# A change to a kernel

A Trainium2 kernel in raw Bass. Each change is traced through the code before it is run; then its result is given, and at the end why.

## The inputs

The reference program's inputs, by name, type and shape:

~~~text
L0_attn_x: float32 [8, 1024, 256]
L0_attn_ln_w: float32 [2, 256]
L0_attn_ln_b: float32 [2, 256]
L0_attn_in_proj_w: float32 [2, 1160, 256]
L0_attn_conv_w: float32 [2, 640, 4]
L0_attn_conv_b: float32 [2, 640]
L0_attn_dt_bias: float32 [2, 8]
L0_attn_A_log: float32 [2, 8]
L0_attn_D: float32 [2, 8]
L0_attn_rms_w: float32 [2, 512]
L0_attn_out_proj_w: float32 [2, 256, 512]
L0_ffn_qweights: int32 [6, 256, 256]
L0_ffn_scales: float32 [6, 256, 16]
L0_ffn_biases: float32 [6, 256]
L0_ffn_lora_a: float32 [6, 32, 256]
L0_ffn_lora_b: float32 [6, 256, 32]
L0_ffn_ln_gamma: float32 [3, 256]
L0_ffn_ln_beta: float32 [3, 256]
~~~

## The kernel

This version passes the check below. Parts that the changes do not touch are left out, as marked.

~~~python
from contextlib import ExitStack
import numpy as np
import concourse.bass as bass
from concourse import mybir
F32 = mybir.dt.float32
F32R = mybir.dt.float32r
BF16 = mybir.dt.bfloat16
I32 = mybir.dt.int32
ALU = mybir.AluOpType
ACT = mybir.ActivationFunctionType
P = 128
DM = 256
KD = DM // P
DI = 512
T = DI // P
NH = 8
HD = 64
# ... lines 18 to 21 left out
CHUNKS = LEN // P
NB = 4
GROUPS = SEQ // NB
ITEMS = CHUNKS * GROUPS
W = NB * P
HALO = TAPS - 1
EPS = 1e-5
QCONV = T + 1
PARTS = 3
ROWS = 64
BLOCKS = 3
RANK = 32
UNITS = 4
SLOTS = ITEMS * BLOCKS
# ... lines 36 to 38 left out
C_SEL = C_MASK + NH * P
# ... lines 40 to 43 left out
def constants():
# ... lines 45 to 49 left out
    for half in range(2):
        for dup in range(2):
            for part in range(PARTS):
                for h in range(NH):
                    row = ROWS * half + PARTS * NH * dup + NH * part + h
                    c[row, C_MASK + h * P:C_MASK + (h + 1) * P] = -1 if dup else 1
                    if not dup:
                        odd = h % 2
                        at = C_SEL + P * odd + HD * odd
                        c[row, at:at + HD] = 1
# ... lines 60 to 68 left out
def over_items(eng, step):
    for layer in range(LAYERS):
        for p in range(2):
            step(ITEMS * layer + p, layer, 0, p)
        with eng.Fori(0, CHUNKS - 2) as i:
            for p in range(2):
                step(2 * i + (ITEMS * layer + 2 + p), layer, i + 1, p)
        for p in range(2):
            step(ITEMS * layer + ITEMS - 2 + p, layer, CHUNKS - 1, p)
def follows(n, by):
    return not isinstance(n, int) or n + by < LAYERS * ITEMS
def layer_of(n, layer, by):
    return (n + by) // ITEMS if isinstance(n, int) else layer
def follows_any(n):
    return not isinstance(n, int) or n > 0
def starts_layer(n):
    return isinstance(n, int) and n % ITEMS == 0 and n < LAYERS * ITEMS
def ends_sequence(n):
    return isinstance(n, int) and n % ITEMS >= ITEMS - GROUPS
MOMENTS = ("sum2", "gap", "within", "gap2", "spread", "mean")
def moments(nc, dve, tiles, stats, mom, var, s_stats, s_mom, s_var, n, sign=1, ready=lambda b: None, factor=1.0, eps=EPS):
    for b in range(NB):
        ready(b)
        nc.vector.bn_stats(stats[:, b, :], tiles[b]).then_inc(s_stats, 1)
    combine(nc, dve, stats, mom, var, s_stats, s_mom, s_var, n, sign, factor, eps)
def combine(nc, dve, stats, mom, var, s_stats, s_mom, s_var, n, sign=1, factor=1.0, eps=EPS):
    at = {name: mom[:, i, :] for i, name in enumerate(MOMENTS)}
    dve.wait_ge(s_stats, NB * n + NB)
    nc.vector.tensor_tensor(at["gap"], stats[:, :, 1], stats[:, :, 4], ALU.subtract).then_inc(s_mom, 1)
    nc.vector.tensor_tensor(at["within"], stats[:, :, 2], stats[:, :, 5], ALU.add).then_inc(s_mom, 1)
    nc.vector.tensor_tensor(at["sum2"], stats[:, :, 1], stats[:, :, 4], ALU.add).then_inc(s_mom, 1)
    dve.wait_ge(s_mom, 6 * n + 1)
    nc.vector.tensor_tensor(at["gap2"], at["gap"], at["gap"], ALU.mult).then_inc(s_mom, 1)
    dve.wait_ge(s_mom, 6 * n + 4)
    nc.vector.scalar_tensor_tensor(at["spread"], at["gap2"], DM / 4.0, at["within"], ALU.mult, ALU.add).then_inc(s_mom, 1)
    nc.vector.tensor_scalar(at["mean"], at["sum2"], 0.5 * sign, None, ALU.mult).then_inc(s_mom, 1)
    dve.wait_ge(s_mom, 6 * n + 5)
    nc.vector.tensor_scalar(var, at["spread"], factor / DM, eps, ALU.mult, ALU.add).then_inc(s_var, 1)
# ... lines 107 to 111 left out
def mamba_layers(nc, x, h, out, w):
    with ExitStack() as ctx:
        def sb(name, shape, dt=F32):
            return ctx.enter_context(nc.sbuf_tensor(f"L_{name}", shape, dt))
        def bank(name):
            return ctx.enter_context(nc.psum_tensor(f"L_{name}", [P, 512], F32))
        def sem(name):
            return nc.alloc_semaphore(name=f"L_{name}")
# ... lines 120 to 126 left out
        def vector(layer, name, i=0, n=None):
            return vec[:, layer, V_AT[name] + i:V_AT[name] + (VECTORS[name] if n is None else i + n)]
# ... lines 129 to 136 left out
        hin = [sb(f"hin{p}", [P, NB, DM]) for p in range(2)]
        hres = [sb(f"hres{p}", [P, NB, DM]) for p in range(2)]
        var0, mean0, rstd0 = sb("var0", [P, NB]), [sb(f"mean0_{p}", [P, NB]) for p in range(2)], [sb(f"rstd0_{p}", [P, NB]) for p in range(2)]
        stats, mom, var, rstd, shift = sb("stats", [P, NB, 6]), sb("mom", [P, 6, NB]), sb("var", [P, NB]), sb("rstd", [P, NB]), sb("shift", [P, NB])
# ... lines 141 to 172 left out
        BIAS_AT = NB
        h_in = [sem(f"h_in{p}") for p in range(2)]
# ... lines 175 to 209 left out
        def _(sp):
            def load_in(n, layer, c, p):
                wait(sp, u_turned, KD * (n - 1))
                if layer > 0 and isinstance(n, int) and n < ITEMS + GROUPS + 1:
                    sp.wait_ge(stored, 16 * (n - ITEMS + 1))
                sp.dma_start(hin[p][:, :, :], item_tokens(src[layer], c, p)).then_inc(h_in[p], 16)
# ... lines 216 to 222 left out
            def step(n, layer, c, p):
# ... lines 224 to 229 left out
                if isinstance(n, int) and n == ITEMS:
                    sp.wait_ge(stored, 16 * ITEMS)
# ... lines 232 to 242 left out
            store(LAYERS * ITEMS - 1, LAYERS - 1, CHUNKS - 1, 1)
            sp.wait_ge(stored, 16 * LAYERS * ITEMS)
        @block.tensor
        def _(pe):
            def turn_u(n, p):
                pe.wait_ge(ln_done, n + 1)
                wait(pe, z_done, T * n)
                for kd in range(KD):
                    for b in range(NB):
                        last = nc.tensor.transpose(front[kd][:, b * P:(b + 1) * P], hin[p][:, b, kd * P:(kd + 1) * P], ident[:, :])
                    last.then_inc(u_turned, 1)
            def fold_bias(layer):
# ... lines 255 to 257 left out
                else:
                    pe.wait_ge(ss_done, ITEMS * layer - 1)
# ... lines 260 to 264 left out
                at = BIAS_AT + 2 * T + 1
                for kd in range(KD):
                    last = nc.tensor.matmul(ybank[1][:, at:at + NH], lnb_rows[:, kd, :], raw[:, kd, NPROJ - NH:NPROJ],
                                            start=kd == 0, stop=kd == KD - 1)
                last.then_inc(bias_summed, 1)
            def project_dt(n):
                if starts_layer(n):
                    pe.wait_ge(lo_ready, KD * (n // ITEMS + 1))
# ... lines 273 to 501 left out
            result(LAYERS * ITEMS - 1, LAYERS - 1, 1)
        @block.scalar
        def _(act):
            def norm(n, p):
                act.wait_ge(ln_shift, n + 1)
                for b in range(NB):
                    last = nc.scalar.activation(hin[p][:, b, :], hin[p][:, b, :], ACT.Identity, bias=shift[:, b:b + 1], scale=rstd[:, b:b + 1])
                last.then_inc(ln_done, 1)
            def round_u(n):
                for kd in range(KD):
# ... lines 512 to 514 left out
                    nc.scalar.activation(uhi[:, kd, :], front[kd][:, :], ACT.Copy).then_inc(u_hi, 1)
            def keep_dt(n):
# ... lines 517 to 520 left out
                nc.scalar.activation(dtT[0:NH, :], front[0][0:NH, :], ACT.Copy).then_inc(dt_kept, 1)
# ... lines 522 to 538 left out
            def keep_halo(n, g):
                act.wait_ge(x_raw, QCONV * n + QCONV)
                act.wait_ge(halo_set, n + 1)
                if isinstance(n, int) and n >= ITEMS and n % ITEMS < GROUPS:
                    act.wait_ge(halo_cleared, (n // ITEMS - 1) * GROUPS + g + 1)
                nc.scalar.activation(halo[g][:, :, :, :].rearrange("p q b i -> p (q b) i"),
                                     xpad[:, :, :, P:P + HALO].rearrange("p q b i -> p (q b) i"), ACT.Copy).then_inc(halo_kept, 1)
# ... lines 546 to 572 left out
            def keep_b(n):
                act.wait_ge(bt_turned, n + 1)
                wait(act, st_ready, 2 * n)
                nc.scalar.activation(bt[:, :, :], mix[1][:, :].rearrange("p (b c) -> p b c", b=NB)[:, :, 0:NS], ACT.Copy).then_inc(bt_done, 1)
# ... lines 577 to 582 left out
            def fold_weights(layer):
                act.wait_ge(raw_in, 16 * (layer + 1))
                wait(act, proj, N_PROJ * ITEMS * layer)
                for kd in range(KD):
                    nc.scalar.activation(whi[:, kd, :], raw[:, kd, :], ACT.Copy, scale=vector(layer, "ln_w", kd, 1)).then_inc(hi_ready, 1)
# ... lines 588 to 671 left out
        def _(pool):
# ... lines 673 to 675 left out
            def model_norm(n, p):
                wait(pool, res_normed, 2 * (n - 1))
                rsqrt(rstd0[p], var0, ln0_var, 2 * n + 1, ln0_rstd)
            def layer_norm(n):
                wait(pool, ln_done, n)
                rsqrt(rstd, var, ln_var, n, ln_rstd)
                pool.wait_ge(ln_rstd, n + 1)
                pool.wait_ge(ln_mom, 6 * n + 6)
                nc.gpsimd.tensor_tensor(shift[:, :], mom[:, 5, :], rstd[:, :], ALU.mult).then_inc(ln_shift, 1)
            def second_operands(n):
                pool.wait_ge(dops, 2 * n + 2)
                wait(pool, ec_ready, NB * n)
                nc.gpsimd.tensor_tensor(dmov[:, 1, :, :], dmovT[:, 1, :].unsqueeze(1).broadcast_to([P, NH, P]), mask[:, :, :],
                                        ALU.mult).then_inc(dmov2_done, 1)
            def add_squares(n, t):
                pool.wait_ge(y_sq, T * n + t + 1)
                wait(pool, sq_added, (T - 1) * n + t - 1)
                nc.gpsimd.tensor_tensor(sq[:, 0, :], sq[:, 0, :], sq[:, t, :], ALU.add).then_inc(sq_added, 1)
            def norm_residual(n, c, p):
# ... lines 695 to 699 left out
                nc.gpsimd.tensor_tensor(hres[p][:, :, :], hres[p][:, :, :], rstd0[p][:, :].unsqueeze(2).broadcast_to([P, NB, DM]),
                                        ALU.mult).then_inc(res_normed, 1)
            def gate(n, t):
                pool.wait_ge(y_skip, T * n + t + 1)
                pool.wait_ge(z_done, T * n + T)
                nc.gpsimd.tensor_tensor(yg[:, t, :], yg[:, t, :], sz[:, t, :], ALU.mult).then_inc(y_gated, 1)
            def first_tap(n, layer, p, i):
# ... lines 707 to 711 left out
                nc.gpsimd.tensor_tensor(xc[p][:, q, :].rearrange("p (b i) -> p b i", b=NB), xpad[:, q, :, 0:P],
                                        vector(layer, "conv_w", q * TAPS, 1).unsqueeze(2).broadcast_to([P, NB, P]), ALU.mult).then_inc(tap0, 1)
            def to_end(n, p, b):
# ... lines 715 to 718 left out
                nc.gpsimd.tensor_tensor(wx[:, b, :, :], dtx[:, b, :, :], decay[p][:, b, :].unsqueeze(2).broadcast_to([P, NH, HD]),
                                        ALU.mult).then_inc(wx_done, 1)
            def decay_state(n, p):
# ... lines 722 to 725 left out
                nc.gpsimd.tensor_tensor(sdec[:, :, :, :], state[p][:, :, :, :], sdecay[p][:, :, :].unsqueeze(3).broadcast_to([P, NB, T, HD]),
                                        ALU.mult).then_inc(sdec_done, 1)
# ... lines 728 to 778 left out
        def _(dve):
            def layer_moments(n, layer, c, p):
                dve.wait_ge(h_in[p], 16 * (CHUNKS * layer + c + 1))
                wait(dve, ln_shift, n)
                twice = dict(factor=1.0 + EPS, eps=EPS * EPS) if layer == 0 else {}
                moments(nc, dve, [hin[p][:, b, :] for b in range(NB)], stats, mom, var[:, :], ln_stats, ln_mom, ln_var, n, sign=-1, **twice)
                if layer == 0:
                    wait(dve, ln0_rstd, n)
                    wait(dve, res_normed, 2 * (n - 1))
                    nc.vector.tensor_scalar(mean0[p][:, :], mom[:, 0, :], 0.5, None, ALU.mult).then_inc(ln0_var, 1)
                    nc.vector.tensor_scalar(var0[:, :], mom[:, 4, :], 1.0 / DM, EPS, ALU.mult, ALU.add).then_inc(ln0_var, 1)
            def fold_rows(layer):
                dve.wait_ge(vec_in, 16)
                wait(dve, bias_summed, layer)
                for kd in range(KD):
                    nc.vector.tensor_scalar(lnb_rows[:, kd, :], ones[:, :], vector(layer, "ln_b", kd, 1), None, ALU.mult).then_inc(rows_ready, 1)
            def fold_weights(layer):
                for kd in range(KD):
                    dve.wait_ge(hi_ready, KD * layer + kd + 1)
                    nc.vector.scalar_tensor_tensor(wlo[:, kd, :], raw[:, kd, :], vector(layer, "ln_w", kd, 1), whi[:, kd, :].bitcast(F32),
                                                   ALU.mult, ALU.subtract).then_inc(lo_ready, 1)
            def keep_bias(layer):
# ... lines 801 to 803 left out
                nc.vector.tensor_tensor(cbias[:, layer, :], ybank[1][:, BIAS_AT + T:BIAS_AT + 2 * T + 1], now, ALU.mult).then_inc(cbias_scaled, 1)
                dve.wait_ge(cbias_scaled, layer + 1)
                nc.vector.tensor_tensor(cbias[:, layer, :], cbias[:, layer, :], vector(layer, "conv_b"), ALU.add)
                at = BIAS_AT + 2 * T + 1
                nc.vector.tensor_tensor(dtb[:, layer, :], ybank[1][:, at:at + NH], vector(layer, "dt_bias"), ALU.add).then_inc(bias_ready, 1)
            def fold_outputs(layer):
                dve.wait_ge(wo_in, 16 * LAYERS)
                for t in range(T):
                    last = nc.vector.tensor_scalar(wo[layer][:, t, :], wo[layer][:, t, :], vector(layer, "rms_w", t, 1), None, ALU.mult)
# ... lines 813 to 821 left out
            def bias_dt(n, layer):
# ... lines 823 to 825 left out
                nc.vector.tensor_tensor(dtraw[:, :, :], front[0][:, :].rearrange("p (b h) -> p b h", b=NB)[:, :, 0:NH],
                                        dtb[:, layer, :].unsqueeze(1).broadcast_to([P, NB, NH]), ALU.add).then_inc(dt_biased, 1)
            def finish_dt(n, layer, p):
                dve.wait_ge(dt_ln, n + 1)
                nc.vector.scalar_tensor_tensor(dtv[p][:, :, :], dtraw[:, :, :], 0.0, dtln[:, :, :], ALU.max, ALU.add).then_inc(dt_done, 1)
                dve.wait_ge(dt_done, n + 1)
                nc.vector.tensor_tensor(da[:, :, :], dtv[p][:, :, :], aneg[:, layer, :].unsqueeze(1).broadcast_to([P, NB, NH]),
                                        ALU.mult).then_inc(da_done, 1)
            def split_sums(n):
# ... lines 835 to 843 left out
                def beside(i):
                    at = (PARTS + i) * NB * NH
                    return front[0][:, at:at + NB * NH].rearrange("p (b h) -> p b h", b=NB)
# ... lines 847 to 857 left out
            def decay_operands(n):
# ... lines 859 to 861 left out
                for i, to in enumerate((dstat, dmovT)):
                    nc.vector.tensor_scalar(to[:, :, :].rearrange("p a j -> p (a j)"), turned, col[:, 2 * i:2 * i + 1], col[:, 2 * i + 1:2 * i + 2],
                                            ALU.mult, ALU.add).then_inc(dops, 1)
            def first_operands(n):
                dve.wait_ge(dops, 2 * n + 2)
                wait(dve, ec_ready, NB * n)
                nc.vector.tensor_tensor(dmov[:, 0, :, :], dmovT[:, 0, :].unsqueeze(1).broadcast_to([P, NH, P]), mask[:, :, :],
                                        ALU.mult).then_inc(dmov_done, 1)
# ... lines 870 to 876 left out
            def clear_halo(n, g):
                dve.wait_ge(halo_kept, n + 1)
                nc.vector.memset(halo[g][:, :, :, :], 0.0).then_inc(halo_cleared, 1)
                dve.wait_ge(halo_cleared, n // ITEMS * GROUPS + g + 1)
            def convolve(n, layer, p, i, step):
# ... lines 882 to 886 left out
                if step == 0:
                    dve.wait_ge(tap0, QCONV * n + i + 1)
                    nc.vector.scalar_tensor_tensor(acc, acc, weight(3), to, ALU.mult, ALU.add).then_inc(taps, 1)
                elif step == 1:
                    dve.wait_ge(taps, 3 * QCONV * n + 3 * i + 1)
                    nc.vector.scalar_tensor_tensor(acc, xpad[:, q, :, 1:1 + P], weight(1), acc, ALU.mult, ALU.add).then_inc(taps, 1)
                else:
                    dve.wait_ge(taps, 3 * QCONV * n + 3 * i + 2)
                    nc.vector.scalar_tensor_tensor(to, xpad[:, q, :, 2:2 + P], weight(2), acc, ALU.mult, ALU.add).then_inc(taps, 1)
            def mask_scores(n):
                dve.wait_ge(g_done, n + 1)
                nc.vector.tensor_tensor(gm[:, :, :], ybank[0][:, :].rearrange("p (b i) -> p b i", b=NB),
                                        tri[:, :].unsqueeze(1).broadcast_to([P, NB, P]), ALU.mult).then_inc(gm_done, 1)
            def weigh(n, q):
# ... lines 901 to 904 left out
                nc.vector.tensor_tensor(m[:, b, 4 * half:4 * half + 4, :], dbank[half][:, :].rearrange("p (h i) -> p h i", i=P),
                                        gm[:, b, :].unsqueeze(1).broadcast_to([P, NH // 2, P]), ALU.mult).then_inc(m_done, 1)
            def scale_x(n, p, b):
                dve.wait_ge(xt_done, NB * n + b + 1)
                nc.vector.tensor_tensor(dtx[:, b, :, :], mix[(b + 1) % 2][:, :].rearrange("p (h d) -> p h d", h=NH),
                                        dtv[p][:, b, :].unsqueeze(2).broadcast_to([P, NH, HD]), ALU.mult).then_inc(dtx_done, 1)
            def scale_c(n, b):
                dve.wait_ge(ec_exp, NB * n + b + 1)
                nc.vector.tensor_tensor(cs[:, b, :, :], mix[b % 2][:, :].rearrange("p (t i) -> p t i", t=T), cc[:, b * P:(b + 1) * P].unsqueeze(1).broadcast_to([P, T, P]),
                                        ALU.mult).then_inc(cs_done, 1)
            def skip(n, layer, p, t):
                dve.wait_ge(y_ready, T * n + t + 1)
                nc.vector.scalar_tensor_tensor(yg[:, t, :], xc[p][:, t, :], vector(layer, "D", t, 1), ybank[t % 2][:, :], ALU.mult, ALU.add).then_inc(y_skip, 1)
            def add_state(n, p, s):
# ... lines 919 to 925 left out
                nc.vector.tensor_tensor(state[p][:, 2 * s:2 * s + 2, :, :], mix[s][:, :].rearrange("p (b t d) -> p b t d", b=2, t=T),
                                        sdec[:, 2 * s:2 * s + 2, :, :], ALU.add).then_inc(state_done, 1)
            def mean_square(n):
                dve.wait_ge(ss_ready, n + 1)
                nc.vector.tensor_scalar(ssq[:, :], ybank[1][:, 0:NB], 1.0 / DI, EPS, ALU.mult, ALU.add).then_inc(ss_done, 1)
            def finish(n, layer, c, p, s):
# ... lines 932 to 938 left out
                for b in (2 * s, 2 * s + 1):
                    nc.vector.scalar_tensor_tensor(hres[p][:, b, :], mix[1 - s][:, (b % 2) * DM:(b % 2 + 1) * DM], rrms[:, b:b + 1],
                                                   hres[p][:, b, :], ALU.mult, ALU.add).then_inc(h_done, 1)
# ... lines 942 to 1056 left out
            nc.vector.tensor_scalar(aneg[:, :, :], aexp[:, :, :], -1.0, None, ALU.mult)
            front_part(0, 0)
            over_items(dve, step)
            finish(LAYERS * ITEMS - 1, LAYERS - 1, None, 1, 1)
def mlp(nc, h, x, out, w):
    with ExitStack() as keep:
        def sb(name, shape, dt=F32):
            return keep.enter_context(nc.sbuf_tensor(f"M_{name}", shape, dt))
        whi = sb("whi", [P, 2 * BLOCKS, KD, DM], F32R)
        wlo = sb("wlo", [P, 2 * BLOCKS, KD, DM], F32R)
        ident = sb("ident", [P, P])
        rowsel = sb("rowsel", [PARTS * 32, P], BF16)
        bias3 = sb("bias3", [PARTS * 32, BLOCKS, DM], BF16)
        bias = sb("bias", [P, BLOCKS, KD])
        gamma = sb("gamma", [P, BLOCKS, KD])
        beta = sb("beta", [P, BLOCKS, KD])
        power = sb("power", [P, NB])
        hin = [[sb(f"hin{u}_{p}", [P, NB, DM]) for p in range(2)] for u in range(UNITS)]
        xin = [sb(f"xin{u}", [P, NB, DM]) for u in range(UNITS)]
        h_in = [nc.alloc_semaphore(name=f"M_h_in{u}") for u in range(UNITS)]
        def load(sp, t):
            round_, u = divmod(t, UNITS)
            for to, of in ((hin[u][round_ % 2], h), (xin[u], x)):
                sp.dma_start(to[:, :, :], item_tokens(of, t // GROUPS, t % GROUPS)).then_inc(h_in[u], 16)
        prepare_mlp(nc, w, locals())
        mlp_items(nc, out, locals())
def prepare_mlp(nc, w, k):
# ... lines 1084 to 1086 left out
    N = 2 * BLOCKS
    with ExitStack() as ctx:
        def sb(name, shape, dt=F32):
            return ctx.enter_context(nc.sbuf_tensor(f"M_{name}", shape, dt))
        def sem(name):
            return nc.alloc_semaphore(name=f"M_{name}")
# ... lines 1093 to 1100 left out
        brow = sb("brow", [P, BLOCKS, DM])
        part = [sb(f"part{i}", [P, BLOCKS, DM], BF16) for i in range(PARTS)]
        rest = [sb(f"rest{i}", [P, BLOCKS, DM]) for i in range(PARTS - 1)]
# ... lines 1104 to 1107 left out
            sem(x) for x in ("loaded", "spreadout", "stepped", "scaled_done", "full_done", "hi_done", "lo_done"))
        split, prepared = sem("split"), sem("prepared")
        block = ctx.enter_context(nc.Block())
        loads = [
            (q[:, :, :, :], w["qweights"].rearrange("j (k p) o -> p j k o", p=P)),
            (scales[:, :, :], w["scales"].rearrange("j g o -> g j o")),
            (spread[:, :], w["spread"]),
            (la[:, :, :], w["lora_a"].rearrange("j r d -> r j d")),
            (lb[:, :, :], w["lora_b"].rearrange("j r o -> r j o")),
            (brow[:, :, :], w["biases"].rearrange("(m e) o -> e m o", e=2)[0].partition_broadcast(P)),
            (ident[:, :], w["constants"][:, C_IDENT:C_IDENT + P]),
            (rowself[:, :], w["rowsel"]),
            (gamma[:, :, :], w["gamma"].rearrange("m p k -> p m k")),
            (beta[:, :, :], w["beta"].rearrange("m p k -> p m k")),
        ]
        for m in range(BLOCKS):
            loads.append((bias[:, m, :], w["bias_columns"][2 * m + 1]))
        LOADED = 16 * len(loads)
        @block.sync
        def _(sp):
            for to, of in loads[0::2]:
                sp.dma_start(to, of).then_inc(loaded, 16)
            for t in range(UNITS):
                load(sp, t)
        @block.scalar
        def _(act):
            for to, of in loads[1::2]:
                act.dma_start(to, of).then_inc(loaded, 16)
            for j in range(N):
                act.wait_ge(full_done, j + 1)
                nc.scalar.activation(whi[:, j, :, :], full[:, j, :, :], ACT.Copy).then_inc(hi_done, 1)
        @block.tensor
        def _(pe):
            pe.wait_ge(loaded, LOADED)
            for j in range(N):
                wait(pe, full_done, j - 1)
                for kd in range(KD):
                    nc.tensor.matmul(scale_ps[j % 2][:, kd, :], spread[:, kd * P:(kd + 1) * P], scales[:, j, :], start=True, stop=True)
                    last = nc.tensor.matmul(lora_ps[j % 2][:, kd, :], la[:, j, kd * P:(kd + 1) * P], lb[:, j, :], start=True, stop=True)
                last.then_inc(spreadout, 1)
        @block.vector
        def _(dve):
            def low_part(j):
                dve.wait_ge(hi_done, j + 1)
                nc.vector.tensor_tensor(wlo[:, j, :, :], full[:, j, :, :], whi[:, j, :, :].bitcast(F32), ALU.subtract).then_inc(lo_done, 1)
            nc.vector.memset(power[:, :], -0.5)
            dve.wait_ge(loaded, LOADED)
            nc.vector.tensor_scalar(steps[:, :, :, :], q[:, :, :, :], 1.0 / 7.5, -1.0, ALU.mult, ALU.add).then_inc(stepped, 1)
            dve.wait_ge(stepped, 1)
            left = brow
            for i in range(PARTS):
                nc.vector.tensor_copy(part[i][:, :, :], left[:, :, :]).then_inc(split, 1)
                dve.wait_ge(split, 2 * i + 1)
                nc.vector.tensor_copy(bias3[32 * i:32 * i + 32, :, :], part[i][32 * i:32 * i + 32, :, :])
                if i < PARTS - 1:
                    nc.vector.tensor_tensor(rest[i][:, :, :], left[:, :, :], part[i][:, :, :], ALU.subtract).then_inc(split, 1)
                    dve.wait_ge(split, 2 * i + 2)
                    left = rest[i]
            nc.vector.tensor_copy(rowsel[:, :], rowself[:, :]).then_inc(prepared, 1)
            dve.wait_ge(prepared, 1)
            for j in range(N):
                dve.wait_ge(spreadout, j + 1)
                nc.vector.tensor_tensor(scaled[:, j % 2, :, :], steps[:, j, :, :], scale_ps[j % 2][:, :, :], ALU.mult).then_inc(scaled_done, 1)
                dve.wait_ge(scaled_done, j + 1)
                nc.vector.tensor_tensor(full[:, j, :, :], scaled[:, j % 2, :, :], lora_ps[j % 2][:, :, :], ALU.add).then_inc(full_done, 1)
                if j > 0:
                    low_part(j - 1)
            low_part(N - 1)
            dve.wait_ge(lo_done, N)
def mlp_items(nc, out, k):
    whi, wlo, ident, rowsel, bias3, bias, gamma, beta, power = (
        k[n] for n in ("whi", "wlo", "ident", "rowsel", "bias3", "bias", "gamma", "beta", "power"))
    hin, xin, h_in, load = (k[n] for n in ("hin", "xin", "h_in", "load"))
    with ExitStack() as ctx:
        def sb(name, shape, dt=F32):
            return [ctx.enter_context(nc.sbuf_tensor(f"M_{name}{u}", shape, dt)) for u in range(UNITS)]
        def sem(name):
            return nc.alloc_semaphore(name=f"M_{name}")
        normed = xin
        nrm, hT, g = sb("nrm", [P, NB, DM]), sb("hT", [P, KD, W]), sb("g", [P, KD, W])
# ... lines 1188 to 1201 stand in the diff
        stored = [sem(f"stored{u}") for u in range(UNITS)]
        LAST = BLOCKS - 1
        def block_of(n):
            return n % (UNITS * BLOCKS) // UNITS
        def item_of(n):
# ... lines 1207 to 1219 stand in the diff
                wait(sp, stored[u], 16 * (t // UNITS - 1))
                load(sp, t)
            def store(n):
                if not runs(n, LAST):
                    return
                t, u = item_of(n), n % UNITS
# ... lines 1226 to 1234 stand in the diff
                sp.wait_ge(stored[u], 16 * ITEMS // UNITS)
        @block.tensor
        def _(pe):
            def turn_in(n):
                if not runs(n, 0):
                    return
                t, u = item_of(n), n % UNITS
                pe.wait_ge(n0_done, t + 1)
                wait(pe, out_added, 2 * (t - UNITS + 1))
                for kd in range(KD):
                    for b in range(NB):
                        last = nc.tensor.transpose(lin[u][kd][:, b * P:(b + 1) * P], normed[u][:, b, kd * P:(kd + 1) * P], ident[:, :])
                    last.then_inc(in_turned, 1)
            def first_linear(n, half):
                if not runs(n):
                    return
                u, m = n % UNITS, block_of(n)
                if half == 0:
                    pe.wait_ge(h_lo, 2 * n + 2)
                for b in (2 * half, 2 * half + 1):
                    to = lin[u][half][:, (b % 2) * DM:(b % 2 + 1) * DM]
                    nc.tensor.matmul(to, rowsel[:, :], bias3[:, m, :], start=True, stop=False, skip_group_check=True)
                    passes = [(kd, a, ww) for kd in range(KD) for a, ww in ((ahi, whi), (ahi, wlo), (alo, whi))]
                    for j, (kd, a, ww) in enumerate(passes):
                        last = nc.tensor.matmul(to, a[u][:, kd, b * P:(b + 1) * P], ww[:, 2 * m, kd, :],
                                                start=False, stop=j == len(passes) - 1, skip_group_check=True)
                last.then_inc(first_done, 1)
            def turn_normed(n):
                if not runs(n):
                    return
                u = n % UNITS
                pe.wait_ge(b_normed, NB * n + NB)
                for kd in range(KD):
                    for b in range(NB):
                        last = nc.tensor.transpose(lin[u][kd][:, b * P:(b + 1) * P], nrm[u][:, b, kd * P:(kd + 1) * P], ident[:, :])
                    last.then_inc(b_turned, 1)
            def second_linear(n, o):
                if not runs(n):
                    return
                u, m = n % UNITS, block_of(n)
                if o == 0:
                    pe.wait_ge(g_lo, 2 * n + 2)
                passes = [(kd, ww, a) for kd in range(KD) for ww, a in ((whi, ahi), (wlo, ahi), (whi, alo))]
                for j, (kd, ww, a) in enumerate(passes):
                    last = nc.tensor.matmul(lin[u][o][:, :], ww[:, 2 * m + 1, kd, o * P:(o + 1) * P], a[u][:, kd, :],
                                            start=j == 0, stop=j == len(passes) - 1)
                last.then_inc(second_done, 1)
            def turn_out(n, half):
                if not runs(n, LAST):
                    return
                u = n % UNITS
                if half == 0:
                    pe.wait_ge(h_added, 2 * n + 2)
                for b in (2 * half, 2 * half + 1):
                    for kd in range(KD):
                        last = nc.tensor.transpose(lin[u][half][:, (b % 2) * DM + kd * P:(b % 2) * DM + (kd + 1) * P],
                                                   hT[u][:, kd, b * P:(b + 1) * P], ident[:, :])
                last.then_inc(out_turned, 1)
            def step(n):
                turn_in(n + 1)
                second_linear(n - 2, 0)
                turn_normed(n - 1)
                second_linear(n - 2, 1)
                first_linear(n + 1, 0)
                turn_out(n - 2, 0)
                turn_out(n - 2, 1)
                first_linear(n + 1, 1)
            for n in range(-8, SLOTS + 8):
                step(n)
        @block.scalar
        def _(act):
            def copy_in(n, kd):
                if not runs(n, 0):
                    return
                t, u = item_of(n), n % UNITS
                if kd == 0:
# ... lines 1311 to 1316 stand in the diff
                u = n % UNITS
                if b == 0:
                    act.wait_ge(b_shift, n + 1)
                nc.scalar.activation(nrm[u][:, b, :], lin[u][b // 2][:, (b % 2) * DM:(b % 2 + 1) * DM], ACT.Identity,
                                     bias=shift[u][:, b, :], scale=rstd[u][:, b, :]).then_inc(b_normed, 1)
            def gelu(n, kd):
                if not runs(n):
                    return
                u, m = n % UNITS, block_of(n)
                act.wait_ge(b_turned, 2 * n + kd + 1)
                nc.scalar.activation(g[u][:, kd, :], lin[u][kd][:, :], ACT.Gelu,
                                     bias=beta[:, m, kd:kd + 1], scale=gamma[:, m, kd:kd + 1]).then_inc(b_gelu, 1)
            def round_g(n, kd):
                if not runs(n):
                    return
                u = n % UNITS
                act.wait_ge(b_gelu, 2 * n + kd + 1)
                nc.scalar.activation(ahi[u][:, kd, :], g[u][:, kd, :], ACT.Copy).then_inc(g_hi, 1)
            def step(n):
                normalise(n - 2, 0)
# ... lines 1337 to 1344 stand in the diff
                round_g(n - 2, 1)
            for n in range(-8, SLOTS + 8):
# ... lines 1347 to 1356 stand in the diff
                if not runs(n):
                    return
                u = n % UNITS
# ... lines 1360 to 1367 stand in the diff
                u = n % UNITS
                pool.wait_ge(h_hi, 2 * n + kd + 1)
                nc.gpsimd.tensor_tensor(alo[u][:, kd, :], hT[u][:, kd, :], ahi[u][:, kd, :].bitcast(F32), ALU.subtract).then_inc(h_lo, 1)
            def rest_g(n, kd):
                if not runs(n):
                    return
                u = n % UNITS
                pool.wait_ge(g_hi, 2 * n + kd + 1)
                nc.gpsimd.tensor_tensor(alo[u][:, kd, :], g[u][:, kd, :], ahi[u][:, kd, :].bitcast(F32), ALU.subtract).then_inc(g_lo, 1)
            def step(n):
                rest_g(n - 2, 0)
# ... lines 1379 to 1427 stand in the diff
                u = n % UNITS
                if b % 2 == 0:
                    dve.wait_ge(first_done, 2 * n + b // 2 + 1)
                nc.vector.bn_stats(stats[u][:, b, :], lin[u][b // 2][:, (b % 2) * DM:(b % 2 + 1) * DM]).then_inc(b_stats, 1)
            def block_moments(n):
# ... lines 1433 to 1439 stand in the diff
                u, m = n % UNITS, block_of(n)
                dve.wait_ge(second_done, 2 * n + kd + 1)
                nc.vector.scalar_tensor_tensor(hT[u][:, kd, :], lin[u][kd][:, :], bias[:, m, kd:kd + 1], hT[u][:, kd, :],
                                               ALU.add, ALU.add).then_inc(h_added, 1)
            def add_out(n, j):
                if not runs(n, LAST):
                    return
                t, u = item_of(n), n % UNITS
                dve.wait_ge(out_turned, 2 * t + j + 1)
                nc.vector.tensor_tensor(held(n, u)[:, 2 * j:2 * j + 2, :], lin[u][j][:, :].rearrange("p (b d) -> p b d", b=2),
                                        held(n, u)[:, 2 * j:2 * j + 2, :], ALU.add).then_inc(out_added, 1)
# ... lines 1451 to 1472 stand in the diff
def program(nc, x, out, w):
    h = [nc.dram_tensor(f"h{i}", [SEQ, LEN, DM], F32, kind="Internal").ap() for i in range(2)]
    for phase in (
            lambda: mamba_layers(nc, x, h[0], h[1], w),
            lambda: mlp(nc, h[1], x, out, w)):
        with nc.cleanup_on_exit():
            phase()
def laid_out(inputs):
    spread = np.zeros((DM // QGROUP, DM), np.float32)
    spread[np.arange(DM) // QGROUP, np.arange(DM)] = 1
    rowsel = np.zeros((PARTS * 32, P), np.float32)
    rowsel[::32] = 1
    a = {n.split("_", 2)[2]: np.asarray(v) for n, v in inputs.items()}
    def swap(v):
        return v.transpose(0, 2, 1)
    def columns(v, rows=P):
        return swap(v.reshape(v.shape[0], -1, rows))
    def taps(v):
        return v.reshape(LAYERS, QCONV, P, TAPS).transpose(0, 2, 1, 3).reshape(LAYERS, P, QCONV * TAPS)
    def rows(v):
        return np.broadcast_to(v[:, None, :], (LAYERS, P, v.shape[1]))
    def heads(v):
        return np.repeat(columns(v, 2), HD, axis=1)
    vectors = {"ln_w": columns(a["ln_w"]), "ln_b": columns(a["ln_b"]), "rms_w": columns(a["rms_w"]), "conv_w": taps(a["conv_w"]),
               "conv_b": columns(a["conv_b"]), "dt_bias": rows(a["dt_bias"]), "A_log": rows(a["A_log"]), "D": heads(a["D"])}
    arrays = {
        "x": a["x"], "vectors": np.concatenate([vectors[n] for n in VECTORS], axis=2).transpose(1, 0, 2),
        "in_proj": swap(a["in_proj_w"]), "out_proj": swap(a["out_proj_w"]),
        "qweights": swap(a["qweights"]), "scales": swap(a["scales"]), "biases": a["biases"],
        "lora_a": a["lora_a"], "lora_b": swap(a["lora_b"]), "gamma": columns(a["ln_gamma"]), "beta": columns(a["ln_beta"]),
        "bias_columns": columns(a["biases"]),
        "constants": constants(), "spread": spread, "rowsel": rowsel,
    }
    return {f"in_{n}": np.ascontiguousarray(v) for n, v in arrays.items()}
def kernel(**inputs):
    import concourse.bacc as bacc
    from concourse.bass_utils import run_bass_kernel_spmd
    arrays = laid_out(inputs)
    nc = bacc.Bacc("TRN2", target_bir_lowering=False, num_devices=1)
    w = {n[3:]: nc.dram_tensor(n, v.shape, mybir.dt.from_np(v.dtype), kind="ExternalInput").ap() for n, v in arrays.items()}
    out = nc.dram_tensor("out", OUTPUT[0], F32, kind="ExternalOutput").ap()
    program(nc, w["x"], out, w)
    result = run_bass_kernel_spmd(nc, [arrays], core_ids=[0])
    return result.results[0]["out"]
~~~

## The check

Each version is built for the chip and then run in the instruction-level simulator with its race detector on. The run must end, and the outputs must be finite and agree with the reference within bounds. A version can fail by a data race, a semaphore race, a deadlock, NaN or inf, wrong values, a read of memory that it has not written, or a refusal by the build. The simulator fills memory that was never written with NaN and refuses most reads of bytes that still belong to an earlier tile.

## Change 1, to the kernel above

~~~diff
--- before.py
+++ after.py
@@ -1188,14 +1188,14 @@
         ahi, alo = sb("ahi", [P, KD, W], F32R), sb("alo", [P, KD, W], F32R)
         stats, var, rstd, shift = (sb(n, [P, NB, c]) for n, c in (("stats", 6), ("var", 1), ("rstd", 1), ("shift", 1)))
         stats0, var0, rstd0 = (sb(n, [P, NB, c]) for n, c in (("stats0_", 6), ("var0_", 1), ("rstd0_", 1)))
-        mom, mom0 = sb("mom", [P, 6, NB]), sb("mom0_", [P, 6, NB])
+        mv, mv0, mean = sb("mv", [P, NB, 2]), sb("mv0_", [P, NB, 2]), sb("mean", [P, NB])
         lin = [[ctx.enter_context(nc.psum_tensor(f"M_lin{u}{i}", [P, 512], F32)) for i in range(2)] for u in range(UNITS)]
         x1_done, n0_stats, n0_mom, n0_var, n0_rstd, n0_done = (sem(n) for n in ("x1_done", "n0_stats", "n0_mom", "n0_var", "n0_rstd", "n0_done"))
         in_turned, in_copied = sem("in_turned"), sem("in_copied")
         h_hi, h_lo = sem("h_hi"), sem("h_lo")
         first_done = sem("first_done")
         b_stats, b_mom, b_var, b_rstd, b_shift = (sem(n) for n in ("b_stats", "b_mom", "b_var", "b_rstd", "b_shift"))
-        b_normed = sem("b_normed")
+        b_mean, b_normed = sem("b_mean"), sem("b_normed")
         b_turned, b_gelu, g_hi, g_lo = (sem(n) for n in ("b_turned", "b_gelu", "g_hi", "g_lo"))
         second_done, h_added = sem("second_done"), sem("h_added")
         out_turned, out_added = sem("out_turned"), sem("out_added")
@@ -1207,13 +1207,22 @@
             return n // (UNITS * BLOCKS) * UNITS + n % UNITS
         def held(n, u):
             return hin[u][n // (UNITS * BLOCKS) % 2]
+        def held_by(t):
+            return hin[t % UNITS][t // UNITS % 2]
         def runs(n, m=None):
             return 0 <= n < SLOTS and m in (None, block_of(n))
+        def entering(n, first, later):
+            turns = UNITS * BLOCKS
+            if 0 <= n + first < UNITS:
+                return n + first
+            round_, at = divmod(n - later, turns)
+            t = UNITS * (round_ + 1) + at // 2
+            return t if n >= later and at % 2 == 0 and at < 2 * UNITS and t < ITEMS else None
         block = ctx.enter_context(nc.Block())
         @block.sync
         def _(sp):
             def load_item(n):
-                if not runs(n, 0):
+                if n < UNITS or not runs(n, 0):
                     return
                 t, u = item_of(n), n % UNITS
                 sp.wait_ge(in_turned, 2 * (t - UNITS + 1))
@@ -1226,9 +1235,8 @@
                 sp.wait_ge(out_added, 2 * t + 2)
                 sp.dma_start(item_tokens(out, t // GROUPS, t % GROUPS), held(n, u)[:, :, :]).then_inc(stored[u], 16)
             def step(n):
-                if n >= UNITS:
-                    load_item(n + 8)
                 store(n - 4)
+                load_item(n + 11)
             for n in range(0, SLOTS + 6):
                 step(n)
             for u in range(UNITS):
@@ -1311,6 +1319,15 @@
                     wait(act, out_turned, 2 * (t - UNITS + 1))
                 act.wait_ge(in_turned, 2 * t + kd + 1)
                 nc.scalar.activation(hT[u][:, kd, :], lin[u][kd][:, :], ACT.Copy).then_inc(in_copied, 1)
+            def round_h(n, kd):
+                if not runs(n):
+                    return
+                u = n % UNITS
+                if block_of(n) == 0:
+                    act.wait_ge(in_copied, 2 * item_of(n) + kd + 1)
+                else:
+                    act.wait_ge(h_added, 2 * (n - UNITS) + kd + 1)
+                nc.scalar.activation(ahi[u][:, kd, :], hT[u][:, kd, :], ACT.Copy).then_inc(h_hi, 1)
             def normalise(n, b):
                 if not runs(n):
                     return
@@ -1337,8 +1354,10 @@
                 normalise(n - 2, 1)
                 normalise(n - 2, 2)
                 copy_in(n, 0)
+                round_h(n, 0)
                 normalise(n - 2, 3)
                 copy_in(n, 1)
+                round_h(n, 1)
                 gelu(n - 2, 0)
                 round_g(n - 2, 0)
                 gelu(n - 2, 1)
@@ -1347,10 +1366,10 @@
                 step(n)
         @block.gpsimd
         def _(pool):
-            def scale_in(n):
-                if not runs(n, 0):
-                    return
-                t, u = item_of(n), n % UNITS
+            def scale_in(t):
+                if t is None:
+                    return
+                u = t % UNITS
                 pool.wait_ge(n0_var, t + 1)
                 nc.gpsimd.tensor_tensor(rstd0[u][:, :, 0], var0[u][:, :, 0], power[:, :], ALU.pow).then_inc(n0_rstd, 1)
             def block_scale(n):
@@ -1360,8 +1379,8 @@
                 pool.wait_ge(b_var, n + 1)
                 nc.gpsimd.tensor_tensor(rstd[u][:, :, 0], var[u][:, :, 0], power[:, :], ALU.pow).then_inc(b_rstd, 1)
                 pool.wait_ge(b_rstd, n + 1)
-                pool.wait_ge(b_mom, 6 * n + 6)
-                nc.gpsimd.tensor_tensor(shift[u][:, :, 0], mom[u][:, 5, :], rstd[u][:, :, 0], ALU.mult).then_inc(b_shift, 1)
+                pool.wait_ge(b_mean, n + 1)
+                nc.gpsimd.tensor_tensor(shift[u][:, :, 0], mean[u][:, :], rstd[u][:, :, 0], ALU.mult).then_inc(b_shift, 1)
             def rest_h(n, kd):
                 if not runs(n):
                     return
@@ -1379,49 +1398,44 @@
                 rest_g(n - 2, 1)
                 rest_h(n + 1, 0)
                 rest_h(n + 1, 1)
-                scale_in(n + 2)
+                scale_in(entering(n, 2, 4))
                 block_scale(n)
             for n in range(-8, SLOTS + 8):
                 step(n)
         @block.vector
         def _(dve):
-            def add_x(n):
-                if not runs(n, 0):
-                    return
-                u = n % UNITS
-                dve.wait_ge(h_in[u], 32 * (n // (UNITS * BLOCKS) + 1))
-                nc.vector.tensor_tensor(held(n, u)[:, :, :], held(n, u)[:, :, :], xin[u][:, :, :], ALU.add).then_inc(x1_done, 1)
-            def in_stats(n, b):
-                if not runs(n, 0):
-                    return
-                t, u = item_of(n), n % UNITS
+            def add_x(t):
+                if t is None:
+                    return
+                u = t % UNITS
+                dve.wait_ge(h_in[u], 32 * (t // UNITS + 1))
+                nc.vector.tensor_tensor(held_by(t)[:, :, :], held_by(t)[:, :, :], xin[u][:, :, :], ALU.add).then_inc(x1_done, 1)
+            def in_stats(t, b):
+                if t is None:
+                    return
+                u = t % UNITS
                 if b == 0:
                     dve.wait_ge(x1_done, t + 1)
-                nc.vector.bn_stats(stats0[u][:, b, :], held(n, u)[:, b, :]).then_inc(n0_stats, 1)
-            def in_moments(n):
-                if not runs(n, 0):
-                    return
-                u = n % UNITS
-                combine(nc, dve, stats0[u], mom0[u], var0[u][:, :, 0], n0_stats, n0_mom, n0_var, item_of(n))
-            def norm_in(n):
-                if not runs(n, 0):
-                    return
-                t, u = item_of(n), n % UNITS
+                nc.vector.bn_stats(stats0[u][:, b, :], held_by(t)[:, b, :]).then_inc(n0_stats, 1)
+            def in_moments(t):
+                if t is None:
+                    return
+                u = t % UNITS
+                dve.wait_ge(n0_stats, NB * t + NB)
+                for b in range(NB):
+                    nc.vector.bn_aggr(mv0[u][:, b, :], stats0[u][:, b, :]).then_inc(n0_mom, 1)
+                dve.wait_ge(n0_mom, NB * t + NB)
+                nc.vector.tensor_scalar(var0[u][:, :, 0], mv0[u][:, :, 1], EPS, None, ALU.add).then_inc(n0_var, 1)
+            def norm_in(t):
+                if t is None:
+                    return
+                u = t % UNITS
                 dve.wait_ge(n0_rstd, t + 1)
-                dve.wait_ge(n0_mom, 6 * t + 6)
+                dve.wait_ge(n0_mom, NB * t + NB)
                 for b in range(NB):
-                    last = nc.vector.tensor_scalar(normed[u][:, b, :], held(n, u)[:, b, :], mom0[u][:, 5, b:b + 1], rstd0[u][:, b, :],
+                    last = nc.vector.tensor_scalar(normed[u][:, b, :], held_by(t)[:, b, :], mv0[u][:, b, 0:1], rstd0[u][:, b, :],
                                                    ALU.subtract, ALU.mult)
                 last.then_inc(n0_done, 1)
-            def round_h(n, kd):
-                if not runs(n):
-                    return
-                u = n % UNITS
-                if block_of(n) == 0:
-                    dve.wait_ge(in_copied, 2 * item_of(n) + kd + 1)
-                else:
-                    dve.wait_ge(h_added, 2 * (n - UNITS) + kd + 1)
-                nc.vector.tensor_copy(ahi[u][:, kd, :], hT[u][:, kd, :]).then_inc(h_hi, 1)
             def block_stats(n, b):
                 if not runs(n):
                     return
@@ -1433,7 +1447,12 @@
                 if not runs(n):
                     return
                 u = n % UNITS
-                combine(nc, dve, stats[u], mom[u], var[u][:, :, 0], b_stats, b_mom, b_var, n, sign=-1)
+                dve.wait_ge(b_stats, NB * n + NB)
+                for b in range(NB):
+                    nc.vector.bn_aggr(mv[u][:, b, :], stats[u][:, b, :]).then_inc(b_mom, 1)
+                dve.wait_ge(b_mom, NB * n + NB)
+                nc.vector.tensor_scalar(var[u][:, :, 0], mv[u][:, :, 1], EPS, None, ALU.add).then_inc(b_var, 1)
+                nc.vector.tensor_scalar(mean[u][:, :], mv[u][:, :, 0], -1.0, None, ALU.mult).then_inc(b_mean, 1)
             def add_h(n, kd):
                 if not runs(n):
                     return
@@ -1451,22 +1470,20 @@
             def step(n):
                 block_moments(n - 1)
                 add_h(n - 3, 0)
-                norm_in(n + 1)
-                in_stats(n + 2, 0)
                 add_h(n - 3, 1)
-                add_x(n + 7)
-                in_stats(n + 2, 1)
+                norm_in(entering(n, 1, 5))
+                add_x(entering(n, 7, 3))
+                in_stats(entering(n, 2, 4), 0)
+                in_stats(entering(n, 2, 4), 1)
                 add_out(n - 3, 0)
                 add_out(n - 3, 1)
-                in_stats(n + 2, 2)
-                in_stats(n + 2, 3)
                 block_stats(n, 0)
-                in_moments(n + 2)
+                in_stats(entering(n, 2, 4), 2)
                 block_stats(n, 1)
-                round_h(n + 1, 0)
+                in_stats(entering(n, 2, 4), 3)
                 block_stats(n, 2)
+                in_moments(entering(n, 2, 4))
                 block_stats(n, 3)
-                round_h(n + 1, 1)
             for n in range(-8, SLOTS + 8):
                 step(n)
 OUTPUT = ((SEQ, LEN, DM), "float32")
~~~

### Trace

1. Hunks in order.
   - `mom`, `mom0` become `mv`, `mv0` ([P,4,2]) and `mean` ([P,4]); semaphore `b_mean` is added.
   - `held_by` and `entering` are added. `load_item` gains `n < UNITS`.
   - SP step becomes `store(n - 4)`, `load_item(n + 11)`.
   - `round_h(n, kd)` moves from DVE step n-1 to ACT step n. It reads `hT`, writes `ahi`, waits on `in_copied` or `h_added`, and increments `h_hi`.
   - Pool: `scale_in(entering(n, 2, 4))`; `block_scale` waits on `b_mean` and reads `mean`.
   - DVE: `add_x`, `in_stats`, `in_moments`, `norm_in` take an item t. `bn_aggr` replaces `combine`. The step is reordered and both `add_h` calls come first.

2. `entering` by numbers (turns = 12).
   - `norm_in`, (1,5): t=0..3 at n=-1..2, then t=4..7 at n=5,7,9,11.
   - `in_stats`/`in_moments`/`scale_in`, (2,4): t=0..3 at n=-2..1, then n=4,6,8,10.
   - `add_x`, (7,3): n=-7..-4, then n=3,5,7,9.
   - The next round adds 12, and `t < ITEMS` cuts the end. Each t appears once, ascending, in the order add, stats, norm. The counts `NB * t + NB` on `n0_stats` and `n0_mom` match four increments per item.

3. Does a load come in time?
   - Item 4 is slot 12, loaded at SP n=1 after `in_turned` >= 2, which PE gives at n=-1. DVE adds it at n=3.
   - Item 8 is slot 24, at SP n=13, and waits for `stored[0]` >= 16. The store of slot 8 is issued at SP n=12 after `out_added` >= 2, from DVE n=11. DVE needs item 8 at n=15.
   - Item 11 loads at SP n=16 after the store of slot 11 at n=15; `in_turned` >= 16 comes from PE n=14.
   - No cycle. Slots 0..3 come from `load(sp, t)` in `prepare_mlp`, so nothing is loaded twice.

4. Early item buffers.
   - `norm_in(4)` overwrites `xin[0]` at n=5. Item 4's load already waited for item 0's transposes (`in_turned`), and `add_x(4)` read x before.
   - `rstd0[0]` for item 4 is written after `n0_var` 5. That follows h_in, the load, `in_turned` and `n0_done` of item 0, so the old read is finished.

5. Values. `bn_aggr` yields mean and variance of one 256-wide row. Adding EPS equals `spread/DM + eps`. `mean` is negated as `sign=-1` did, and `norm_in` subtracts the positive mean in column 0. `b_mean` rises once per slot and Pool waits n+1. The new operands are SBUF fp32, and `mv` and `mean` are written before being read.

6. Does moving `round_h` make a cycle? For slot s, ACT step s needs DVE step s-1 `add_h(s-4)`, hence PE step s-2 `second_linear(s-4)`, hence Pool and ACT step s-2. Pool step s-1 `rest_h(s)` waits for ACT step s, whose `normalise(s-2)` needs Pool step s-2 and the start of DVE step s-1. PE step s-2 `turn_out(s-4)` needs `add_h(s-4)`, and both of those now come early in DVE step s-1. The dependencies descend, so no deadlock appears.

7. Who still reads `ahi[u]` when `round_h` overwrites it? Take slot 4, u=0, block 1. ACT waits `h_added, 2 * (n - UNITS) + kd + 1`, which is 1 for kd=0, then writes `ahi[0][:, 0, :]`. Count 1 is `add_h(0, 0)`, which waited for `second_done` >= 1: only `second_linear(0, 0)`. Yet `passes` runs over both kd for each o, so `second_linear(0, 1)` also reads `a[u][:, kd, :]` with kd=0. Its completion is `second_done` 2 and shows only as `h_added` 2.

8. What ordered this before? On DVE, `add_h(n - 3, 1)` with its `second_done` >= 2 wait stood earlier in the same step as `round_h(n + 1, 0)`. DVE could not reach the write before that wait. The move leaves that wait behind on DVE.

9. Does another ACT wait supply it? PE step 2 is `turn_in(3)`, `second_linear(0,0)`, `turn_normed(1)`, `second_linear(0,1)`, then the rest.
   - ACT step 3: `copy_in(3)` sees `in_turned` 8, from the front of PE step 2. `gelu(1, 1)` sees `b_turned` 4, from `turn_normed(1)`, still before `second_linear(0,1)`.
   - ACT step 4: `normalise(2, 0)` waits `b_shift` 3, from Pool step 2, from `b_var` 3 at the head of DVE step 3. DVE's newest PE evidence there is `first_done` 6, `first_linear(2, 1)` in PE step 1.
   - `copy_in(4, ·)` does nothing, since slot 4 is block 1.
   - DVE between those points has `add_h(0, 0)` only; `norm_in` and `add_x` rest on older `in_turned` counts.
   None reaches `second_linear(0, 1)`.

10. Middle and end: slot 16 (block 1, s=12) has the same gap with `h_added` 25 against the needed 26, and so has every block 1 or 2 slot. At a block 0 slot such as 12, `copy_in(12, 0)` waits `in_turned` 9 from PE step 11, after `second_linear(8, 1)` in PE step 10, so those are ordered. For kd=1 the count is 2(n-4)+2, which covers both halves.

11. `alo` inherits it: `rest_h(4, 0)` on Pool waits `h_hi` 9, from that same ACT write, and overwrites `alo[0][:, 0, :]`. `second_linear(0, 1)` reads this in its `(whi, alo)` pass. Pool's other waits (`g_hi`, `b_var`) stop at the same PE point. The Trainium skill's architecture page says engines run in parallel and synchronise only through semaphores, so typical timing (ACT busy with gelu and normalise) gives no ordering.

12. Weighing: build, values, deadlock and the new item schedule hold. The missing edge between the PE read of `ahi[u][:, 0, :]` in `second_linear(s, 1)` and the ACT write in `round_h(s + 4, 0)` is there on every schedule, first at slot 4, although actual overlap depends on timing. The forecast is a reported data race on `ahi`, with `alo` close behind.

Verdict before the run: it fails with a data race (chance of passing: 12 in 100).

### Result

The version failed with a data race.

~~~text
RaceCondition: Single-core race (core 0)
WRITE(M_ahi0) without proper synchronization with prior op READ(M_ahi0) which is PE instruction #6892, but this WRITE is only synchronized with PE instructions through #6890.
Prior Instruction I-9141 :  PE Matmult out=[dt.float32@M_lin01_set:[[512, 128], [1, 512]]] in=[dt.float32r@M_ahi0_set:[[1024, 128], [1, 512]], dt.float32r@M_wlo_set+640:[[3072, 128], [1, 128]]] start_tensor_calc=False stop_tensor_calc=False tile_size=(128, 128) tile_position=(0, 0) 
Current Instruction I-11805 : ACT Activation wait:S[M_h_added]>=1 out=[dt.float32r@M_ahi0_set:[[1024, 128], [1, 512]]] in=[dt.float32@M_hT0_set:[[1024, 128], [1, 512]], 0, 1, 0] func=ActivationFunctionType.Copy  update:S[M_h_hi]++1
~~~

## Trying a fix

Step 7 found it. `h_added` >= 1 guards the ACT write; offset 640 = 512 + 128 in `wlo` is kd 0, o 1, the second pass of `second_linear(0, 1)`. PE #6892 needs count 2 before either half; #6890 likely ends step 9's `turn_normed(1)`. Waiting in `round_h` also covers `alo`.

~~~diff
--- before.py
+++ after.py
@@ -1327,5 +1327,5 @@
                     act.wait_ge(in_copied, 2 * item_of(n) + kd + 1)
                 else:
-                    act.wait_ge(h_added, 2 * (n - UNITS) + kd + 1)
+                    act.wait_ge(h_added, 2 * (n - UNITS) + 2)
                 nc.scalar.activation(ahi[u][:, kd, :], hT[u][:, kd, :], ACT.Copy).then_inc(h_hi, 1)
             def normalise(n, b):
~~~

Count 2 of a slot's pair follows `second_linear(s, 1)`, so both ACT writes come after every read of `ahi`, and `rest_h` inherits the order through `h_hi`. The kd=1 half already waited for that count, and `add_h(s, 1)` needs only PE step s+2, which needs ACT no later than step s+3, before `round_h(s + 4, 0)`; no cycle appears. What remains is a fault that this race hid, perhaps in the new item schedule or `bn_aggr`. Chance of passing: 88 in 100.

The patched version passed the check.

The run confirms the simulated pass; the patched version was not run on a chip. The patch cures the fault: in block 1 and 2 slots both halves of `round_h` now follow both `second_linear` calls that read `ahi`, as block 0 slots already did through `in_turned`, and `alo` is covered through `h_hi`, so no other printed place needs mending. Given up is a first-half copy before `add_h(s, 1)`, a little more than PE's reads require, but an order the kernel before the change had too. One sentence of the try is too wide: PE #6892 reads only the kd=0 half of `ahi[0]`, so it bars only the first-half write; the kd=1 half is read by later passes of `second_linear(0, 1)`, and its write already waited for count 2.

## Why change 1 failed

The deciding rule is from the Trainium skill's architecture overview: engines run in parallel and are ordered only through semaphores, so the waits ahead of an overwrite, taken together, must cover every reader on another engine of what is overwritten. Before the change, `round_h(n + 1, 0)` stood on DVE behind `add_h(n - 3, 1)`, whose `second_done` wait covered both halves. Without that edge a chip could overwrite an operand still being read; the failing version was not run there.

The trace in hindsight. Steps 7 to 9 decided it and hold. One phrase in step 1 is false: "both `add_h` calls come first"; `block_moments(n - 1)` precedes them, as step 9 itself uses ("at the head of DVE step 3"). The recounted values 25 and 26 for slot 16, and 9 for slot 12, hold. The hazard on `alo` in step 11 was not reported; the patched version does not have it, since `h_hi` 9 now follows `h_added` 2. The passing run also agrees with steps 3 to 6 on loads, values and the absence of deadlock in the simulator.

To carry over. When an instruction that overwrites a shared operand moves to another engine, list the waits that stood before it on the old queue, and check that the waits on the new one, the instruction's own or those before it, still cover every reader, including a later matmul group that reads the same half again.
